# A change to a kernel

A Trainium2 kernel in raw Bass for eight cores. Each change is traced through the code before it is run; then its result is given, and at the end why.

## The inputs

From the reference program:

~~~python
kernel_name = 'mk_prb_d1_jaxref_1024_ba21f0'
def setup_inputs(seed: int = 0):
    np.random.seed(seed)
    _w = jnp.asarray
    def _L0_attn_setup():
        import jax, jax.numpy as jnp
        import numpy as np
        D_MODEL = 1024
        N_HEADS = 16
        HEAD_DIM = D_MODEL // N_HEADS
        ROPE_BASE = 10000.0
        def _rope_tables(T, dtype=jnp.float32):
            half = HEAD_DIM // 2
            inv_freq = 1.0 / ROPE_BASE ** (jnp.arange(0, HEAD_DIM, 2, dtype=jnp.float32) / HEAD_DIM)
            t = jnp.arange(T, dtype=jnp.float32)
            freqs = jnp.einsum('i,j->ij', t, inv_freq)
            return (jnp.cos(freqs).astype(dtype), jnp.sin(freqs).astype(dtype))
        def _apply_rotary(x, cos, sin):
            B, T, H, D = x.shape
            xr = x.reshape(B, T, H, D // 2, 2)
            x0, x1 = (xr[..., 0], xr[..., 1])
            c = cos[None, :, None, :]
            s = sin[None, :, None, :]
            out = jnp.stack([x0 * c - x1 * s, x0 * s + x1 * c], axis=-1)
            return out.reshape(B, T, H, D)
        key = jax.random.key(seed)
        ks = jax.random.split(key, 5)
        x = jax.random.normal(ks[0], (4, 1024, D_MODEL), dtype=jnp.float32)
        init = 1.0 / np.sqrt(D_MODEL)
        Wq = jax.random.uniform(ks[1], (D_MODEL, D_MODEL), jnp.float32, -init, init)
        Wk = jax.random.uniform(ks[2], (D_MODEL, D_MODEL), jnp.float32, -init, init)
        Wv = jax.random.uniform(ks[3], (D_MODEL, D_MODEL), jnp.float32, -init, init)
        Wo = jax.random.uniform(ks[4], (D_MODEL, D_MODEL), jnp.float32, -init, init)
        return {'x': x, 'Wq': Wq, 'Wk': Wk, 'Wv': Wv, 'Wo': Wo}
    _L0_attn_in = _L0_attn_setup()
    def _L0_ffn_setup():
        import jax, jax.numpy as jnp
        import numpy as np
        EMB_DIM = 1024
        HIDDEN = int(2 / 3 * 4 * EMB_DIM)
        NUM_EXPERTS = 8
        TOP_K = 2
        B, S = (4, 1024)
        key = jax.random.key(seed)
        ks = jax.random.split(key, 5)
        sc = 1.0 / np.sqrt(EMB_DIM)
        sh = 1.0 / np.sqrt(HIDDEN)
        return {'x': jax.random.normal(ks[0], (B, S, EMB_DIM), dtype=jnp.float32), 'Wg': jax.random.normal(ks[1], (NUM_EXPERTS, EMB_DIM), dtype=jnp.float32) * sc, 'W1': jax.random.normal(ks[2], (NUM_EXPERTS, HIDDEN, EMB_DIM), dtype=jnp.float32) * sc, 'W2': jax.random.normal(ks[3], (NUM_EXPERTS, HIDDEN, EMB_DIM), dtype=jnp.float32) * sc, 'W3': jax.random.normal(ks[4], (NUM_EXPERTS, EMB_DIM, HIDDEN), dtype=jnp.float32) * sh}
    _L0_ffn_in = _L0_ffn_setup()
    _d = {
        "L0_attn_x": _L0_attn_in["x"],
        "L0_attn_Wq": _L0_attn_in["Wq"],
        "L0_attn_Wk": _L0_attn_in["Wk"],
        "L0_attn_Wv": _L0_attn_in["Wv"],
        "L0_attn_Wo": _L0_attn_in["Wo"],
        "L0_ffn_Wg": _L0_ffn_in["Wg"],
        "L0_ffn_W1": _L0_ffn_in["W1"],
        "L0_ffn_W2": _L0_ffn_in["W2"],
        "L0_ffn_W3": _L0_ffn_in["W3"],
    }
    _x0 = _d["L0_attn_x"]
    _d["L0_attn_x"] = jax.random.normal(jax.random.fold_in(jax.random.key(seed), 1), (8, 2048, 1024), dtype=_x0.dtype)
    del _x0
    return _d
~~~

## The kernel

This version passes the check below. Parts that the changes do not touch are left out, as marked.

~~~python
import contextlib
import numpy as np
import concourse.bacc as bacc
import concourse.bass as bass
import concourse.mybir as mybir
from concourse.bass_utils import run_bass_kernel_spmd
F32 = mybir.dt.float32
BF16 = mybir.dt.bfloat16
I32 = mybir.dt.int32
AF = mybir.ActivationFunctionType
ALU = mybir.AluOpType
AX = mybir.AxisListType
T = 2048
D = 1024
KC = 8
NB = 16
NT = 4
NHP = 8
E = 8
HCH = 22
EPS = 1e-5
SCALE = 0.125
NBLK = 39
SLOTS = NBLK * 128
NPAIR = 20
NGRP = 5
HG = ((0, 6), (6, 12), (12, 17), (17, 22))
NQUAD = 10
NH = 8
NPT = 10
LAG = 2
A_XN = 0
A_QA = 32768
A_KA = 65536
A_V = 98304
A_AO = 131584
A_W = 164352
A_PT = 180736
A_C1 = 190976
A_TMP = 193536
A_KEEP = 211968
A_END = 212800
A_XW = 180736
A_RES = 188928
A_AOT = 197120
A_XG = 32768
# ... lines 47 to 49 left out
A_SCR = 202752
A_HQ = (194560, 129024, 200704)
A_CMB = 145408
def n_ch(q):
    return (q + 4) // 4
def groups_until(q, h):
    return sum(NH * n_ch(i) for i in range(q)) + h * n_ch(q)
def group_at(g):
    q = sum(groups_until(i, NH) <= g for i in range(NB))
    g -= groups_until(q, 0)
    return q, g // n_ch(q), g % n_ch(q)
def quad_blocks(q):
    return range(q * 4, min(q * 4 + 4, NBLK))
NPAIRS = HCH * NPAIR
NUNIT = 8 * NBLK
CH_HALF = sum(NH * n_ch(q) + 1 for q in range(NB))
GR_HALF = sum(NH * n_ch(q) for q in range(NB))
def build_nc():
# ... lines 68 to 70 left out
    wqk_l = dt("wqk_l", [2, 128, 8192], F32, kind="ExternalInput").ap()
# ... lines 72 to 86 left out
    mr_d = dt("mr_d", [2 * NB, NH, 256], BF16).ap()
    w3_b = dt("w3_b", [2, HCH, 128, 4096], BF16).ap()
    with contextlib.ExitStack() as ctx:
        en = ctx.enter_context
        base = (nc.sbuf_base + 31) // 32 * 32
        en(nc.sbuf_tensor("arena", [128, A_END], mybir.dt.uint8))
        def at(name, shape, dtype, off):
            return nc.alloc_sbuf_tensor_at(name, shape, dtype, offset=base + off)
# ... lines 95 to 109 left out
        qa = at("qa", [128, NH * T], BF16, A_QA)
        ka = at("ka", [128, NH * T], BF16, A_KA)
# ... lines 112 to 114 left out
        wqk = at("wqk", [128, 8192], BF16, A_W)
        wo = [at(f"wo{i}", [128, D], BF16, A_W + i * 2048) for i in range(NHP)]
        pt = [at(f"pt{i}", [128, 512], BF16, A_PT + i * 1024) for i in range(NPT)]
        tri = at("tri_s", [128, 256], BF16, A_C1)
        i128f = at("i128f", [128, 128], F32, A_C1 + 512)
        cmx = at("cmx", [128, 128], F32, A_C1 + 1024)
        nm = at("nm", [128, 32], F32, A_C1 + 1536)
        rinv = at("rinv", [128, 8], F32, A_C1 + 1664)
        mrow = at("mrow", [8, 256], BF16, A_C1 + 1728)
        i128b = at("i128b", [128, 128], BF16, A_KEEP)
# ... lines 125 to 146 left out
        pp = en(nc.psum_tensor("pp", [128, 4096], F32))
        def sem(n):
            return en(nc.semaphore(n))
        c_i128f, c_tri, c_wgr, c_rc = sem("c_i128f"), sem("c_tri"), sem("c_wgr"), sem("c_rc")
        c_ct, c_st, c_i128b = sem("c_ct"), sem("c_st"), sem("c_i128b")
        d_x = [sem(f"d_x{g}") for g in range(4)]
        d_wqk, d_wv = sem("d_wqk"), sem("d_wv")
        d_wo, d_zero, d_scat, d_xgT = sem("d_wo"), sem("d_zero"), sem("d_scat"), sem("d_xgT")
        d_mr, d_mw = sem("d_mr"), sem("d_mw")
        d_xw = (sem("d_xw0"), sem("d_xw1"))
        d_res = (sem("d_res0"), sem("d_res1"))
        d_w12 = (sem("d_w120"), sem("d_w121"))
# ... lines 159 to 169 left out
        g_zero, g_ones = sem("g_zero"), sem("g_ones")
# ... lines 171 to 175 left out
        p_qk, p_qt, p_v, p_s1, p_s2, p_pv = (sem("p_qk"), sem("p_qt"), sem("p_v"), sem("p_s1"),
                                             sem("p_s2"), sem("p_pv"))
        v_rps, v_rp, v_mx, v_nm, v_ao = sem("v_rps"), sem("v_rp"), sem("v_mx"), sem("v_nm"), sem("v_ao")
        a_qt, a_v, a_ex, a_aot = sem("a_qt"), sem("a_v"), sem("a_ex"), sem("a_aot")
# ... lines 180 to 184 left out
        qa_ht = qa[:].rearrange("p (h t) -> p h t", h=NH)
        ka_ht = ka[:].rearrange("p (h t) -> p h t", h=NH)
        va_bh = va[:].rearrange("p (b h c) -> p b h c", b=NB, h=16)
        ao_bh = ao[:].rearrange("p (b h c) -> p b h c", b=NB, h=16)
# ... lines 189 to 193 left out
        def _(e):
# ... lines 195 to 203 left out
            e.wait_ge(g_zero, 1)
            for j in range(NBLK):
                e.dma_start(xg[j * 128:(j + 1) * 128, :], zt[:]).then_inc(d_zero, 16)
            n_mx = 0
            for half in range(2):
                n_mx += NH * n_ch(0) + n_ch(1) + 1
                for qb in range(NB):
                    if qb > 0:
                        n_mx += (NH - 1) * n_ch(qb) + (n_ch(qb + 1) if qb + 1 < NB else 0) + 1
                    e.wait_ge(v_mx, n_mx)
                    e.dma_start(mr_d[half * NB + qb], mrow[:]).then_inc(d_mw, 16)
                    e.wait_ge(d_mw, 16 * (half * NB + qb + 1))
                    e.dma_start(qa_ht[64:66, :, qb * 128:(qb + 1) * 128],
                                mr_d[half * NB + qb].rearrange("h (r t) -> r h t", r=2)).then_inc(d_mr, 16)
            e.wait_ge(p_pv, 2 * GR_HALF)
            e.wait_ge(d_scat, 16 * 2 * NB)
            e.wait_ge(v_ao, 4 * NB)
            for b in range(2):
                e.dma_start(xw[b][:], x_in[b * 128:(b + 1) * 128, :]).then_inc(d_xw[b], 16)
# ... lines 223 to 244 left out
            e.wait_ge(p_h, NPAIRS)
            e.wait_ge(d_hst[0], 16 * HCH * NGRP // 2)
            e.wait_ge(d_hst[1], 16 * HCH * NGRP // 2)
            e.wait_ge(d_xgT, 16 * 8)
            n_quad = 0
            for h in range(2):
                for c0, c1 in HG:
                    for q in range(NQUAD):
                        w = len(quad_blocks(q)) * 128
                        ring = n_quad % 3
                        if n_quad >= 3:
                            po = n_quad - 3
                            e.wait_ge(p_y, (po // NQUAD) * NBLK + min((po % NQUAD) * 4 + 4, NBLK))
                        hv = hq[ring][:].rearrange("p (c t) -> p c t", c=6)
                        e.dma_start(hv[:, 0:c1 - c0, 0:w],
# ... lines 260 to 267 left out
        def _(e):
            e.memset(zt[:], 0.0).then_inc(g_zero, 1)
            e.dma_start(i128b[:], i128_in).then_inc(c_i128b, 16)
            e.dma_start(tri[:], tri_in).then_inc(c_tri, 16)
            for i in range(4):
                e.dma_start(wqk[:, i * 2048:(i + 1) * 2048],
                            wqk_l[0, :, i * 2048:(i + 1) * 2048]).then_inc(d_wqk, 16)
            e.wait_ge(v_xn, NB)
            e.wait_ge(a_xnr, NB)
            e.wait_ge(p_xt, NB)
            e.wait_ge(g_zero, 1)
            e.memset(ka[64:66, :], 1.0).then_inc(g_ones, 1)
            e.wait_ge(g_ones, 1)
            e.memset(va_bh[:, :, :, 64], 1.0).then_inc(g_ones, 1)
            e.wait_ge(v_rt, 1)
            e.wait_ge(d_zero, 16 * NBLK)
            for b in range(NB):
                for k in range(2):
                    e.indirect_dma_start(
                        xg[:, :], bass.IndirectOffsetOnAxis(ap=slots[:, k * NB + b:k * NB + b + 1], axis=0),
                        xnr[:, b * D:(b + 1) * D], None).then_inc(d_scat, 16)
            e.wait_ge(d_scat, 16 * 2 * NB)
            for i in range(4):
                e.dma_start(wv[:, i * 2048:(i + 1) * 2048],
                            wv_l[:, i * 2048:(i + 1) * 2048]).then_inc(d_wv, 16)
            e.wait_ge(p_qk, NB)
            for i in range(4):
                e.dma_start(wqk[:, i * 2048:(i + 1) * 2048],
                            wqk_l[1, :, i * 2048:(i + 1) * 2048]).then_inc(d_wqk, 16)
            for m in range(2 * HCH):
                h, c = m // HCH, m % HCH
                gh = sum(c >= c1 for _, c1 in HG)
                e.dma_start(w3_b[h, c], w3_l[h, c]).then_inc(d_cv[h * 4 + gh], 16)
            e.wait_ge(p_qk, 2 * NB)
            e.wait_ge(p_v, NB)
            for i in range(NHP):
                e.dma_start(wo[i][:], wo_r[i]).then_inc(d_wo, 16)
            for k in range(KC):
                e.dma_start(w12[0][k][:], w12_l[0, k]).then_inc(d_w12[0], 16)
            e.wait_ge(p_wo, 2 * NB)
            for c in range(1, HCH):
                if c >= 2:
                    e.wait_ge(p_h, NPAIR * (c - 1))
                for k in range(KC):
                    e.dma_start(w12[c % 2][k][:], w12_l[c, k]).then_inc(d_w12[c % 2], 16)
            e.wait_ge(d_y, 16 * NQUAD)
            e.wait_ge(a_ev, HCH * NGRP)
            for i in range(2):
                e.wait_ge(d_hst[i], 16 * HCH * NGRP // 2)
            for tb in range(NB):
                if tb >= 2:
                    e.wait_ge(d_out[tb % 2], 16 * (tb // 2))
                e.indirect_dma_start(ya[tb % 2][:], None, y_d[0][:, :], bass.IndirectOffsetOnAxis(
                    ap=slots[:, tb:tb + 1], axis=0)).then_inc(d_g[tb % 2], 16)
                e.indirect_dma_start(yb[tb % 2][:], None, y_d[0][:, :], bass.IndirectOffsetOnAxis(
                    ap=slots[:, NB + tb:NB + tb + 1], axis=0)).then_inc(d_g[tb % 2], 16)
            e.wait_ge(p_y, 7 * NBLK)
            e.wait_ge(d_y, 16 * 2 * NQUAD)
            for tb in range(NB):
                if tb >= 8:
                    e.wait_ge(d_out2[tb % 8], 16)
                e.indirect_dma_start(ya2[tb % 8][:], None, y_d[1][:, :], bass.IndirectOffsetOnAxis(
                    ap=slots[:, tb:tb + 1], axis=0)).then_inc(d_g2[tb % 8], 16)
                e.indirect_dma_start(yb2[tb % 8][:], None, y_d[1][:, :], bass.IndirectOffsetOnAxis(
                    ap=slots[:, NB + tb:NB + tb + 1], axis=0)).then_inc(d_g2[tb % 8], 16)
        @block.tensor
        def _(e):
            e.wait_ge(c_i128f, 16)
            e.wait_ge(c_wgr, 16)
            def gate(b):
                e.wait_ge(v_xnf, b + 1)
                for kc in range(KC):
                    r = e.matmul(pp[:, 3584 + b * 8:3592 + b * 8],
                                 xnf[b % 2][:, kc * 128:(kc + 1) * 128],
                                 wgr[:, kc * 8:(kc + 1) * 8], start=kc == 0, stop=kc == KC - 1)
                r.then_inc(p_gate, 1)
# ... lines 344 to 370 left out
            def head_transposes(half, b):
                m = half * NB + b
                e.wait_ge(v_rp, m + 1)
                if m > 0:
                    e.wait_ge(a_qt, m)
                for i in range(16):
                    tp = pp[:, (4 + i // 8) * 512:(5 + i // 8) * 512].bitcast(BF16)
                    r = e.transpose(tp[0:64, (i % 8) * 128:(i % 8 + 1) * 128],
                                    qkr[m % 2][:, i * 64:(i + 1) * 64], i128b[:])
                r.then_inc(p_qt, 1)
            def project_qk(half):
                e.wait_ge(d_wqk, 64 * (half + 1))
                for b in range(NB):
                    m = half * NB + b
                    if b >= 2:
                        e.wait_ge(v_rps, m - 1)
                    for n in range(2):
                        o = (m % 2) * 1024 + n * 512
                        for k in range(KC):
                            r = e.matmul(pp[:, o:o + 512],
                                         xn[:, k * T + b * 128:k * T + (b + 1) * 128],
                                         wqk[:, k * 1024 + n * 512:k * 1024 + (n + 1) * 512],
                                         start=k == 0, stop=k == KC - 1)
                    r.then_inc(p_qk, 1)
                    if b > 0:
                        head_transposes(half, b - 1)
                head_transposes(half, NB - 1)
# ... lines 398 to 411 left out
            for i in range(NBLK):
                e.reg_load(reg_e[i], tab[0:1, i:i + 1])
            n1 = 0
            n2 = 0
            npv = 0
            e.wait_ge(g_ones, 2)
            e.wait_ge(a_v, NB)
            def scores(q, h):
                nonlocal n1
                for c in range(n_ch(q)):
                    w = min(512, (q + 1) * 128 - c * 512)
                    last = c == n_ch(q) - 1
                    o = (n1 % 2) * 512
                    if n1 >= 2:
                        e.wait_ge(v_mx, n1 - 1)
                    r = e.matmul(pp[:, o:o + w], qa_ht[0:64, h, q * 128:(q + 1) * 128],
                                 ka_ht[0:64, h, c * 512:c * 512 + w], start=True, stop=not last)
                    if last:
                        r = e.matmul(pp[:, o + w - 128:o + w], i128b[:], tri[:, 0:128],
                                     start=False, stop=True)
                    r.then_inc(p_s1, 1)
                    n1 += 1
            def max_rows(half, q):
                nonlocal n1
                o = (n1 % 2) * 512
                e.wait_ge(v_nm, half * NB + q + 1)
                e.wait_ge(v_mx, n1 - 1)
                e.transpose(pp[0:8, o:o + 128], nm[:, (q % 4) * 8:(q % 4) * 8 + 8],
                            i128f[:]).then_inc(p_s1, 1)
                n1 += 1
            def weighted(half, g, q, h, c):
                nonlocal npv
                s = (half * NB + q) * 2 + h // 4
                if h % 4 == 0 and c == 0 and s >= 2:
                    e.wait_ge(v_ao, s - 1)
                e.wait_ge(a_ex, g + 1)
                o = (6 + s % 2) * 512 + (h % 4) * 65
                for kb in range(c * 4, min(c * 4 + 4, q + 1)):
                    r = e.matmul(pp[:, o:o + 65], pt[g % NPT][:, (kb - c * 4) * 128:(kb - c * 4 + 1) * 128],
                                 va_bh[:, kb, half * 8 + h, :], start=kb == 0, stop=kb == q)
                r.then_inc(p_pv, 1)
                npv += 1
            def turned(half, q, h):
                nonlocal n2
                for c in range(n_ch(q)):
                    o = (2 + n2 % 4) * 512
                    if n2 >= 4:
                        e.wait_ge(a_ex, n2 - 3)
                    for kb in range(c * 4, min(c * 4 + 4, q + 1)):
                        oo = o + (kb - c * 4) * 128
                        r = e.matmul(pp[:, oo:oo + 128], ka_ht[0:66, h, kb * 128:(kb + 1) * 128],
                                     qa_ht[0:66, h, q * 128:(q + 1) * 128], start=True, stop=kb != q)
                        if kb == q:
                            r = e.matmul(pp[:, oo:oo + 128], i128b[:], tri[:, 128:256],
                                         start=False, stop=True)
                    r.then_inc(p_s2, 1)
                    n2 += 1
                    lag = n2 - 1 - LAG
                    if lag >= half * GR_HALF:
                        weighted(half, lag, *group_at(lag - half * GR_HALF))
            for half in range(2):
                if half == 1:
                    e.wait_ge(v_mx, CH_HALF)
                    e.wait_ge(a_ex, GR_HALF)
                    project_qk(1)
                    e.wait_ge(v_rps, 2 * NB)
                e.wait_ge(a_qt, (half + 1) * NB)
                for h in range(NH):
                    scores(0, h)
                for h in range(NH):
                    scores(1, h)
                    if h == 0:
                        max_rows(half, 0)
                for q in range(NB):
                    e.wait_ge(d_mr, 16 * (half * NB + q + 1))
                    for h in range(NH):
                        if q + 2 < NB:
                            scores(q + 2, h)
                        if h == 0 and q + 1 < NB:
                            max_rows(half, q + 1)
                        turned(half, q, h)
                for g in range((half + 1) * GR_HALF - LAG, (half + 1) * GR_HALF):
                    weighted(half, g, *group_at(g - half * GR_HALF))
            e.wait_ge(d_wo, 16 * NHP)
            e.wait_ge(v_mx, 2 * CH_HALF)
            def rows_out(b):
                e.wait_ge(a_aot, b + 1)
                if b >= 2:
                    e.wait_ge(v_wo, 2 * (b - 1))
                for n in range(2):
                    o = (b % 2) * 1024 + n * 512
                    for hp in range(NHP):
                        r = e.matmul(pp[:, o:o + 512], aot[b % 2][:, hp * 128:(hp + 1) * 128],
                                     wo[hp][:, n * 512:(n + 1) * 512],
                                     start=hp == 0, stop=hp == NHP - 1)
                    r.then_inc(p_wo, 1)
            e.wait_ge(a_ex, 2 * GR_HALF)
            for b in range(NB):
                e.wait_ge(v_ao, 2 * NB + 2 * (b + 1))
                if b >= 2:
                    e.wait_ge(a_aot, b - 1)
                tp = pp[:, (4 + b % 2) * 512:(5 + b % 2) * 512].bitcast(BF16)
                for hp in range(NHP):
                    r = e.transpose(tp[:, hp * 128:(hp + 1) * 128],
                                    ao[:, b * D + hp * 128:b * D + (hp + 1) * 128], i128b[:])
                r.then_inc(p_aot, 1)
                if b > 0:
# ... lines 519 to 523 left out
            def transposes(n):
                c, pi = n // NPAIR, n % NPAIR
                g = n // 4
                if pi % 4 == 0 and g >= 2:
                    e.wait_ge(a_ev, g - 1)
                e.wait_ge(v_hid, n + 1)
                tp = pp[:, (4 + g % 2) * 512:(5 + g % 2) * 512].bitcast(BF16)
                for j in range(min(2, NBLK - pi * 2)):
                    o = (pi % 4) * 256 + j * 128
                    r = e.transpose(tp[:, o:o + 128], hid[n % 4][:, j * 128:(j + 1) * 128], i128b[:])
                r.then_inc(p_tp, 1)
# ... lines 535 to 555 left out
            transposes(NPAIRS - 1)
            e.wait_ge(a_ev, HCH * NGRP)
            e.wait_ge(v_hid, NPAIRS)
            for h in range(2):
# ... lines 560 to 582 left out
        def _(e):
            def rows(b):
                e.wait_ge(v_xn, b + 1)
                e.copy(xnr[:, b * D:(b + 1) * D], xt[b][:]).then_inc(a_xnr, 1)
            def cols(b):
                e.wait_ge(v_xnf, b + 1)
                e.copy(xn_kt[:, :, b * 128:(b + 1) * 128],
                       xnf[b % 2][:].rearrange("p (k t) -> p k t", k=KC)).then_inc(a_xn, 1)
# ... lines 591 to 604 left out
            def head_evicts(half, b):
                m = half * NB + b
                e.wait_ge(p_qt, m + 1)
                tq = pp[0:64, 2048:2560].bitcast(BF16).rearrange("p (h t) -> p h t", h=NH)
                tk = pp[0:64, 2560:3072].bitcast(BF16).rearrange("p (h t) -> p h t", h=NH)
                e.activation(qa_ht[0:64, :, b * 128:(b + 1) * 128], tq, AF.Copy, scale=SCALE)
                e.copy(ka_ht[0:64, :, b * 128:(b + 1) * 128], tk).then_inc(a_qt, 1)
            n2 = 0
            for half in range(2):
                if half == 1:
                    e.wait_ge(p_s2, GR_HALF)
                    e.wait_ge(p_s1, CH_HALF)
                for b in range(NB):
                    head_evicts(half, b)
# ... lines 619 to 621 left out
                        o = (b % 2) * 1024
                        e.copy(va_bh[:, b, :, 0:64],
                               pp[:, o:o + 1024].rearrange("p (h c) -> p h c", h=16)).then_inc(a_v, 1)
                for q in range(NB):
                    for h in range(NH):
                        for c in range(n_ch(q)):
                            w = min(512, (q + 1) * 128 - c * 512)
                            e.wait_ge(p_s2, n2 + 1)
                            if n2 >= NPT:
                                e.wait_ge(p_pv, n2 - NPT + 1)
                            o = (2 + n2 % 4) * 512
                            e.activation(pt[n2 % NPT][:, 0:w], pp[:, o:o + w], AF.Exp).then_inc(a_ex, 1)
                            n2 += 1
            for b in range(NB):
                e.wait_ge(p_aot, b + 1)
# ... lines 637 to 640 left out
            def evict(g):
                w = min(1024, SLOTS - (g % NGRP) * 1024)
                e.wait_ge(p_tp, g * 4 + 4)
                if g >= 2:
                    e.wait_ge(d_hst[g % 2], 16 * (g // 2))
                tp = pp[:, (4 + g % 2) * 512:(5 + g % 2) * 512].bitcast(BF16)
                e.copy(hst[g % 2][:, 0:w], tp[:, 0:w]).then_inc(a_ev, 1)
# ... lines 648 to 659 left out
            def store_y(h, q):
                blks = quad_blocks(q)
                e.wait_ge(v_y, (h * 4 + 3) * NBLK + blks[-1] + 1)
                e.dma_start(y_d[h][blks[0] * 128:(blks[-1] + 1) * 128, :]
                            .rearrange("(j p) n -> p j n", p=128),
                            yac_jn[:, blks[0]:blks[-1] + 1, :]).then_inc(d_y, 16)
            def load_w3(i):
                h, (c0, c1) = i // 4, HG[i % 4]
                e.wait_ge(d_cv[i], 16 * (c1 - c0))
                for cc in range(c0, c1):
                    e.dma_start(w3[i % 2][cc - c0][:], w3_b[h, cc]).then_inc(d_w3[i % 2], 16)
            e.wait_ge(p_h, NPAIRS)
            e.wait_ge(a_ev, HCH * NGRP)
            for i in range(2):
                e.wait_ge(d_hst[i], 16 * HCH * NGRP // 2)
            load_w3(1)
            for i in range(2, 5):
# ... lines 677 to 708 left out
        def _(e):
            n_step = 0
            def step(r):
                nonlocal n_step
                n_step += 1
                r.then_inc(v_step, 1)
                e.wait_ge(v_step, n_step)
            mv = lnst[:, 0:32].rearrange("p (b s) -> p b s", s=2)
            def stats(g):
                e.wait_ge(d_x[g], 16 * 4)
                for b in range(g * 4, g * 4 + 4):
                    e.bn_stats(bns[:, b * 12:b * 12 + 6], xt[b][:, 0:512])
                    r = e.bn_stats(bns[:, b * 12 + 6:b * 12 + 12], xt[b][:, 512:1024])
                step(r)
                for b in range(g * 4, g * 4 + 4):
                    r = e.bn_aggr(lnst[:, b * 2:b * 2 + 2], bns[:, b * 12:b * 12 + 12])
                step(r)
                e.tensor_scalar(lnst[:, 48 + g * 4:52 + g * 4], mv[:, g * 4:g * 4 + 4, 1], EPS, None,
                                ALU.add).then_inc(v_var, 1)
            def norm(g):
                e.wait_ge(a_sd, g + 1)
                step(e.reciprocal(lnst[:, 64 + g * 4:68 + g * 4], lnst[:, 32 + g * 4:36 + g * 4]))
                step(e.scalar_tensor_tensor(lnst[:, 80 + g * 4:84 + g * 4], mv[:, g * 4:g * 4 + 4, 0],
                                            -1.0, lnst[:, 64 + g * 4:68 + g * 4], ALU.mult, ALU.mult))
                for b in range(g * 4, g * 4 + 4):
                    e.tensor_scalar(xt[b][:], xt[b][:], lnst[:, 64 + b:65 + b], lnst[:, 80 + b:81 + b],
                                    ALU.mult, ALU.add).then_inc(v_xn, 1)
            def gather_cols(b):
                e.wait_ge(p_xt, b + 1)
                if b >= 2:
                    e.wait_ge(p_gate, b - 1)
                    e.wait_ge(a_xn, b - 1)
                o = (b % 2) * 1024
                e.tensor_copy(xnf[b % 2][:], pp[:, o:o + 1024]).then_inc(v_xnf, 1)
# ... lines 743 to 749 left out
            def be(i):
                return rt[i][:, 0:128].rearrange("p (b e) -> p b e", e=8)
            def cb(a):
                return a.unsqueeze(2).to_broadcast([128, NB, 8])
# ... lines 754 to 806 left out
            def rope(half):
                for b in range(NB):
                    m = half * NB + b
                    ps = pp[:, (m % 2) * 1024:(m % 2) * 1024 + 1024]
                    cs = cst[:, b * 32:(b + 1) * 32].unsqueeze(1).to_broadcast([128, 32, 32])
                    sn = snt[:, b * 64:(b + 1) * 64].rearrange("p (s f) -> p s f", s=2)
                    pg = ps.rearrange("p (g s f) -> p g s f", g=16, s=2)
                    tg = t2[:].rearrange("p (g s f) -> p g s f", g=16, s=2)
                    e.wait_ge(p_qk, m + 1)
                    e.tensor_tensor(t1[:].rearrange("p (g f) -> p g f", g=32),
                                    ps.rearrange("p (g f) -> p g f", g=32), cs, ALU.mult)
                    for s in range(2):
                        r = e.tensor_tensor(tg[:, :, s, :], pg[:, :, 1 - s, :],
                                            sn[:, s, :].unsqueeze(1).to_broadcast([128, 16, 32]), ALU.mult)
                    r.then_inc(v_rps, 1)
                    e.wait_ge(v_rps, m + 1)
                    if m >= 2:
                        e.wait_ge(p_qt, m - 1)
                    e.tensor_tensor(qkr[m % 2][:], t1[:], t2[:], ALU.add).then_inc(v_rp, 1)
                    e.wait_ge(v_rp, m + 1)
            n1 = 0
            cm_hc = cmx[:].rearrange("p (s h c) -> p s h c", s=4, h=NH)
            def maxima(q, h):
                nonlocal n1
                for c in range(n_ch(q)):
                    w = min(512, (q + 1) * 128 - c * 512)
                    o = (n1 % 2) * 512
                    e.wait_ge(p_s1, n1 + 1)
                    e.reduce_max(cm_hc[:, q % 4, h, c:c + 1], pp[:, o:o + w], axis=AX.X).then_inc(v_mx, 1)
                    n1 += 1
            def neg_max(q):
                e.wait_ge(v_mx, n1)
                e.reduce_max(nm[:, (q % 4) * 8:(q % 4) * 8 + 8], cm_hc[:, q % 4, :, 0:n_ch(q)],
                             axis=AX.X, negate=True).then_inc(v_nm, 1)
            def max_rows(half, q):
                nonlocal n1
                o = (n1 % 2) * 512
                e.wait_ge(p_s1, n1 + 1)
                if half * NB + q >= 1:
                    e.wait_ge(d_mw, 16 * (half * NB + q))
                step(e.tensor_copy(mrow[0:8, 0:128], pp[0:8, o:o + 128]))
                e.tensor_tensor(mrow[0:8, 128:256], pp[0:8, o:o + 128], mrow[0:8, 0:128],
                                ALU.subtract).then_inc(v_mx, 1)
                n1 += 1
            def attended(half, q, s):
                u = (half * NB + q) * 2 + s
                e.wait_ge(p_pv, half * GR_HALF + groups_until(q, s * 4 + 4))
                o = (6 + u % 2) * 512
                ps = pp[:, o:o + 260].rearrange("p (h c) -> p h c", h=4)
                step(e.reciprocal(rinv[:, 0:4], ps[:, :, 64]))
                e.tensor_tensor(ao_bh[:, q, half * 8 + s * 4:half * 8 + s * 4 + 4, :], ps[:, :, 0:64],
                                rinv[:, 0:4].unsqueeze(2).to_broadcast([128, 4, 64]),
                                ALU.mult).then_inc(v_ao, 1)
                e.wait_ge(v_ao, u + 1)
            for half in range(2):
                rope(half)
                for h in range(NH):
                    maxima(0, h)
                neg_max(0)
                for h in range(NH):
                    maxima(1, h)
                    if h == 0:
                        max_rows(half, 0)
                neg_max(1)
                for q in range(NB):
                    for h in range(NH):
                        if q + 2 < NB:
                            maxima(q + 2, h)
                        if h == 0 and q + 1 < NB:
                            max_rows(half, q + 1)
                        if h == 2 and q > 0:
                            attended(half, q - 1, 1)
                        if h == 6:
                            attended(half, q, 0)
                    if q + 2 < NB:
                        neg_max(q + 2)
                attended(half, NB - 1, 1)
            for b in range(NB):
                e.wait_ge(d_xw[b % 2], 16 * (b // 2 + 1))
# ... lines 886 to 903 left out
            def combine(tb):
                p = tb % 2
                e.wait_ge(d_rb[p], 16 * (tb // 2 + 1))
                e.wait_ge(d_g[p], 32 * (tb // 2 + 1))
                step(e.scalar_tensor_tensor(ya[p][:], ya[p][:], gts[:, tb:tb + 1], rb[p][:],
                                            ALU.mult, ALU.add))
                e.scalar_tensor_tensor(ya[p][:], yb[p][:], gts[:, 16 + tb:17 + tb], ya[p][:],
                                       ALU.mult, ALU.add).then_inc(v_cmb, 1)
# ... lines 912 to 938 left out
def _moving(w):
    return np.ascontiguousarray(w.T.reshape(8, 128, -1).transpose(1, 0, 2)).reshape(128, -1)
def _pairs_apart(w):
    return w.reshape(16, 32, 2, 1024).transpose(0, 2, 1, 3).reshape(1024, 1024)
def kernel(L0_attn_x, L0_attn_Wq, L0_attn_Wk, L0_attn_Wv, L0_attn_Wo,
# ... lines 944 to 954 left out
    wqk_l = np.stack([_moving(np.concatenate([Wqp[h * 512:(h + 1) * 512], Wkp[h * 512:(h + 1) * 512]]))
                      for h in range(2)])
# ... lines 957 to 959 left out
    HPAD = HCH * 128
# ... lines 961 to 983 left out
    tri = np.ascontiguousarray(np.concatenate([trineg, trineg.T], 1))
    rc = np.zeros((128, 560), np.float32)
    rc[:, 0:128] = np.tile(8.0 - np.arange(8), 16)[None, :]
    rc[:, 128:256] = np.tile(128.0 * np.arange(16), 8)[None, :]
# ... lines 988 to 1000 left out
~~~

## The check

Each version is built for the chip and then run in the instruction-level simulator with its race detector on. The run must end, and the outputs must be finite and agree with the reference within bounds. A version can fail by a data race, a semaphore race, a deadlock, NaN or inf, wrong values, a read of memory that it has not written, or a refusal by the build. The simulator fills memory that was never written with NaN and refuses most reads of bytes that still belong to an earlier tile.

## Change 1, to the kernel above

~~~diff
--- before.py
+++ after.py
@@ -29,6 +29,11 @@
 NH = 8
 NPT = 10
 LAG = 2
+ONES2 = float(np.array([0x3F803F80], np.uint32).view(np.float32)[0])
+AHEAD = 3
+ORDER = (1, 3, 6, 9, 12, 15, 14, 13, 11, 10, 8, 7, 5, 4, 2, 0)
+NC_EARLY = 12
+NC_HALF = (0, 0, 1, 1, 1, 2, 1, 2, 1, 1, 1, 1, 1, 1, 0, 0)
 A_XN = 0
 A_QA = 32768
 A_KA = 65536
@@ -50,14 +55,14 @@
 A_SCR = 202752
 A_HQ = (194560, 129024, 200704)
 A_CMB = 145408
-def n_ch(q):
-    return (q + 4) // 4
-def groups_until(q, h):
-    return sum(NH * n_ch(i) for i in range(q)) + h * n_ch(q)
+def n_ch(p):
+    return (ORDER[p] + 4) // 4 if p < NB else 0
+def groups_until(p, h):
+    return sum(NH * n_ch(i) for i in range(p)) + h * n_ch(p)
 def group_at(g):
-    q = sum(groups_until(i, NH) <= g for i in range(NB))
-    g -= groups_until(q, 0)
-    return q, g // n_ch(q), g % n_ch(q)
+    p = sum(groups_until(i, NH) <= g for i in range(NB))
+    g -= groups_until(p, 0)
+    return p, g // n_ch(p), g % n_ch(p)
 def quad_blocks(q):
     return range(q * 4, min(q * 4 + 4, NBLK))
 NPAIRS = HCH * NPAIR
@@ -152,7 +157,7 @@
         d_x = [sem(f"d_x{g}") for g in range(4)]
         d_wqk, d_wv = sem("d_wqk"), sem("d_wv")
         d_wo, d_zero, d_scat, d_xgT = sem("d_wo"), sem("d_zero"), sem("d_scat"), sem("d_xgT")
-        d_mr, d_mw = sem("d_mr"), sem("d_mw")
+        d_mr, d_mw, d_qz = sem("d_mr"), sem("d_mw"), sem("d_qz")
         d_xw = (sem("d_xw0"), sem("d_xw1"))
         d_res = (sem("d_res0"), sem("d_res1"))
         d_w12 = (sem("d_w120"), sem("d_w121"))
@@ -204,17 +209,19 @@
             e.wait_ge(g_zero, 1)
             for j in range(NBLK):
                 e.dma_start(xg[j * 128:(j + 1) * 128, :], zt[:]).then_inc(d_zero, 16)
-            n_mx = 0
             for half in range(2):
-                n_mx += NH * n_ch(0) + n_ch(1) + 1
-                for qb in range(NB):
-                    if qb > 0:
-                        n_mx += (NH - 1) * n_ch(qb) + (n_ch(qb + 1) if qb + 1 < NB else 0) + 1
-                    e.wait_ge(v_mx, n_mx)
-                    e.dma_start(mr_d[half * NB + qb], mrow[:]).then_inc(d_mw, 16)
-                    e.wait_ge(d_mw, 16 * (half * NB + qb + 1))
+                if half == 1:
+                    e.wait_ge(p_s2, GR_HALF)
+                    e.dma_start(qa[64:66, :], qa[66:68, :]).then_inc(d_qz, 16)
+                for p in range(NB):
+                    e.wait_ge(v_mx, half * CH_HALF + groups_until(p, NH) + n_ch(p + 1) + p + 1)
+                    e.dma_start(mr_d[half * NB + p], mrow[:]).then_inc(d_mw, 16)
+                    e.wait_ge(d_mw, 16 * (half * NB + p + 1))
+                    if half == 1 and p == 0:
+                        e.wait_ge(d_qz, 16)
+                    qb = ORDER[p]
                     e.dma_start(qa_ht[64:66, :, qb * 128:(qb + 1) * 128],
-                                mr_d[half * NB + qb].rearrange("h (r t) -> r h t", r=2)).then_inc(d_mr, 16)
+                                mr_d[half * NB + p].rearrange("h (r t) -> r h t", r=2)).then_inc(d_mr, 16)
             e.wait_ge(p_pv, 2 * GR_HALF)
             e.wait_ge(d_scat, 16 * 2 * NB)
             e.wait_ge(v_ao, 4 * NB)
@@ -276,8 +283,10 @@
             e.wait_ge(a_xnr, NB)
             e.wait_ge(p_xt, NB)
             e.wait_ge(g_zero, 1)
-            e.memset(ka[64:66, :], 1.0).then_inc(g_ones, 1)
+            e.memset(qa[64:128, :].bitcast(F32), 0.0).then_inc(g_ones, 1)
             e.wait_ge(g_ones, 1)
+            e.memset(ka[64:128, :].bitcast(F32), ONES2).then_inc(g_ones, 1)
+            e.wait_ge(g_ones, 2)
             e.memset(va_bh[:, :, :, 64], 1.0).then_inc(g_ones, 1)
             e.wait_ge(v_rt, 1)
             e.wait_ge(d_zero, 16 * NBLK)
@@ -290,14 +299,31 @@
             for i in range(4):
                 e.dma_start(wv[:, i * 2048:(i + 1) * 2048],
                             wv_l[:, i * 2048:(i + 1) * 2048]).then_inc(d_wv, 16)
-            e.wait_ge(p_qk, NB)
-            for i in range(4):
-                e.dma_start(wqk[:, i * 2048:(i + 1) * 2048],
-                            wqk_l[1, :, i * 2048:(i + 1) * 2048]).then_inc(d_wqk, 16)
-            for m in range(2 * HCH):
+            def cast_w3(m):
                 h, c = m // HCH, m % HCH
                 gh = sum(c >= c1 for _, c1 in HG)
                 e.dma_start(w3_b[h, c], w3_l[h, c]).then_inc(d_cv[h * 4 + gh], 16)
+            m = 0
+            for half in range(2):
+                if half == 0:
+                    for _ in range(NC_EARLY):
+                        cast_w3(m)
+                        m += 1
+                    e.wait_ge(p_qk, NB)
+                    for i in range(4):
+                        e.dma_start(wqk[:, i * 2048:(i + 1) * 2048],
+                                    wqk_l[1, :, i * 2048:(i + 1) * 2048]).then_inc(d_wqk, 16)
+                else:
+                    e.wait_ge(p_s2, GR_HALF)
+                    for _ in range(2 * HCH - NC_EARLY - 2 * sum(NC_HALF)):
+                        cast_w3(m)
+                        m += 1
+                for p in range(NB):
+                    if NC_HALF[p] > 0:
+                        e.wait_ge(d_mr, 16 * (half * NB + min(p + 2, NB - 1) + 1))
+                    for _ in range(NC_HALF[p]):
+                        cast_w3(m)
+                        m += 1
             e.wait_ge(p_qk, 2 * NB)
             e.wait_ge(p_v, NB)
             for i in range(NHP):
@@ -414,34 +440,35 @@
             n1 = 0
             n2 = 0
             npv = 0
-            e.wait_ge(g_ones, 2)
+            e.wait_ge(g_ones, 3)
             e.wait_ge(a_v, NB)
-            def scores(q, h):
+            def scores(p, h, c):
                 nonlocal n1
-                for c in range(n_ch(q)):
-                    w = min(512, (q + 1) * 128 - c * 512)
-                    last = c == n_ch(q) - 1
-                    o = (n1 % 2) * 512
-                    if n1 >= 2:
-                        e.wait_ge(v_mx, n1 - 1)
-                    r = e.matmul(pp[:, o:o + w], qa_ht[0:64, h, q * 128:(q + 1) * 128],
-                                 ka_ht[0:64, h, c * 512:c * 512 + w], start=True, stop=not last)
-                    if last:
-                        r = e.matmul(pp[:, o + w - 128:o + w], i128b[:], tri[:, 0:128],
-                                     start=False, stop=True)
-                    r.then_inc(p_s1, 1)
-                    n1 += 1
-            def max_rows(half, q):
+                q = ORDER[p]
+                w = min(512, (q + 1) * 128 - c * 512)
+                last = c == n_ch(p) - 1
+                o = (n1 % 3) * 512
+                if n1 >= 3:
+                    e.wait_ge(v_mx, n1 - 2)
+                r = e.matmul(pp[:, o:o + w], qa_ht[:, h, q * 128:(q + 1) * 128],
+                             ka_ht[:, h, c * 512:c * 512 + w], start=True, stop=not last)
+                if last:
+                    r = e.matmul(pp[:, o + w - 128:o + w], i128b[:], tri[:, 0:128],
+                                 start=False, stop=True)
+                r.then_inc(p_s1, 1)
+                n1 += 1
+            def max_rows(half, p):
                 nonlocal n1
-                o = (n1 % 2) * 512
-                e.wait_ge(v_nm, half * NB + q + 1)
-                e.wait_ge(v_mx, n1 - 1)
-                e.transpose(pp[0:8, o:o + 128], nm[:, (q % 4) * 8:(q % 4) * 8 + 8],
+                o = (n1 % 3) * 512
+                e.wait_ge(v_nm, half * NB + p + 1)
+                e.wait_ge(v_mx, n1 - 2)
+                e.transpose(pp[0:8, o:o + 128], nm[:, (p % 4) * 8:(p % 4) * 8 + 8],
                             i128f[:]).then_inc(p_s1, 1)
                 n1 += 1
-            def weighted(half, g, q, h, c):
+            def weighted(half, g, p, h, c):
                 nonlocal npv
-                s = (half * NB + q) * 2 + h // 4
+                q = ORDER[p]
+                s = (half * NB + p) * 2 + h // 4
                 if h % 4 == 0 and c == 0 and s >= 2:
                     e.wait_ge(v_ao, s - 1)
                 e.wait_ge(a_ex, g + 1)
@@ -451,45 +478,47 @@
                                  va_bh[:, kb, half * 8 + h, :], start=kb == 0, stop=kb == q)
                 r.then_inc(p_pv, 1)
                 npv += 1
-            def turned(half, q, h):
+            def turned(half, p, h, c):
                 nonlocal n2
-                for c in range(n_ch(q)):
-                    o = (2 + n2 % 4) * 512
-                    if n2 >= 4:
-                        e.wait_ge(a_ex, n2 - 3)
-                    for kb in range(c * 4, min(c * 4 + 4, q + 1)):
-                        oo = o + (kb - c * 4) * 128
-                        r = e.matmul(pp[:, oo:oo + 128], ka_ht[0:66, h, kb * 128:(kb + 1) * 128],
-                                     qa_ht[0:66, h, q * 128:(q + 1) * 128], start=True, stop=kb != q)
-                        if kb == q:
-                            r = e.matmul(pp[:, oo:oo + 128], i128b[:], tri[:, 128:256],
-                                         start=False, stop=True)
-                    r.then_inc(p_s2, 1)
-                    n2 += 1
-                    lag = n2 - 1 - LAG
-                    if lag >= half * GR_HALF:
-                        weighted(half, lag, *group_at(lag - half * GR_HALF))
+                q = ORDER[p]
+                o = (3 + n2 % 3) * 512
+                if n2 >= 3:
+                    e.wait_ge(a_ex, n2 - 2)
+                for kb in range(c * 4, min(c * 4 + 4, q + 1)):
+                    oo = o + (kb - c * 4) * 128
+                    r = e.matmul(pp[:, oo:oo + 128], ka_ht[:, h, kb * 128:(kb + 1) * 128],
+                                 qa_ht[:, h, q * 128:(q + 1) * 128], start=True, stop=kb != q)
+                    if kb == q:
+                        r = e.matmul(pp[:, oo:oo + 128], i128b[:], tri[:, 128:256],
+                                     start=False, stop=True)
+                r.then_inc(p_s2, 1)
+                n2 += 1
+                lag = n2 - 1 - LAG
+                if lag >= half * GR_HALF:
+                    weighted(half, lag, *group_at(lag - half * GR_HALF))
             for half in range(2):
                 if half == 1:
                     e.wait_ge(v_mx, CH_HALF)
                     e.wait_ge(a_ex, GR_HALF)
                     project_qk(1)
                     e.wait_ge(v_rps, 2 * NB)
+                    e.wait_ge(d_qz, 16)
                 e.wait_ge(a_qt, (half + 1) * NB)
-                for h in range(NH):
-                    scores(0, h)
-                for h in range(NH):
-                    scores(1, h)
-                    if h == 0:
-                        max_rows(half, 0)
-                for q in range(NB):
-                    e.wait_ge(d_mr, 16 * (half * NB + q + 1))
+                for i in range(-AHEAD, NB):
+                    p = i + AHEAD
+                    n_t = n_ch(i) if i >= 0 else 0
+                    if i >= 0:
+                        e.wait_ge(d_mr, 16 * (half * NB + i + 1))
                     for h in range(NH):
-                        if q + 2 < NB:
-                            scores(q + 2, h)
-                        if h == 0 and q + 1 < NB:
-                            max_rows(half, q + 1)
-                        turned(half, q, h)
+                        if h == 0 and p == NB:
+                            max_rows(half, NB - 1)
+                        for c in range(max(n_ch(p), n_t)):
+                            if c < n_ch(p):
+                                scores(p, h, c)
+                                if h == 0 and p > 0 and c == n_ch(p) - 1:
+                                    max_rows(half, p - 1)
+                            if c < n_t:
+                                turned(half, i, h, c)
                 for g in range((half + 1) * GR_HALF - LAG, (half + 1) * GR_HALF):
                     weighted(half, g, *group_at(g - half * GR_HALF))
             e.wait_ge(d_wo, 16 * NHP)
@@ -507,7 +536,7 @@
                     r.then_inc(p_wo, 1)
             e.wait_ge(a_ex, 2 * GR_HALF)
             for b in range(NB):
-                e.wait_ge(v_ao, 2 * NB + 2 * (b + 1))
+                e.wait_ge(v_ao, 4 * NB)
                 if b >= 2:
                     e.wait_ge(a_aot, b - 1)
                 tp = pp[:, (4 + b % 2) * 512:(5 + b % 2) * 512].bitcast(BF16)
@@ -622,14 +651,14 @@
                         o = (b % 2) * 1024
                         e.copy(va_bh[:, b, :, 0:64],
                                pp[:, o:o + 1024].rearrange("p (h c) -> p h c", h=16)).then_inc(a_v, 1)
-                for q in range(NB):
+                for p in range(NB):
                     for h in range(NH):
-                        for c in range(n_ch(q)):
-                            w = min(512, (q + 1) * 128 - c * 512)
+                        for c in range(n_ch(p)):
+                            w = min(512, (ORDER[p] + 1) * 128 - c * 512)
                             e.wait_ge(p_s2, n2 + 1)
                             if n2 >= NPT:
                                 e.wait_ge(p_pv, n2 - NPT + 1)
-                            o = (2 + n2 % 4) * 512
+                            o = (3 + n2 % 3) * 512
                             e.activation(pt[n2 % NPT][:, 0:w], pp[:, o:o + w], AF.Exp).then_inc(a_ex, 1)
                             n2 += 1
             for b in range(NB):
@@ -826,60 +855,55 @@
                     e.wait_ge(v_rp, m + 1)
             n1 = 0
             cm_hc = cmx[:].rearrange("p (s h c) -> p s h c", s=4, h=NH)
-            def maxima(q, h):
+            def maxima(p, h):
                 nonlocal n1
-                for c in range(n_ch(q)):
-                    w = min(512, (q + 1) * 128 - c * 512)
-                    o = (n1 % 2) * 512
+                for c in range(n_ch(p)):
+                    w = min(512, (ORDER[p] + 1) * 128 - c * 512)
+                    o = (n1 % 3) * 512
                     e.wait_ge(p_s1, n1 + 1)
-                    e.reduce_max(cm_hc[:, q % 4, h, c:c + 1], pp[:, o:o + w], axis=AX.X).then_inc(v_mx, 1)
+                    e.reduce_max(cm_hc[:, p % 4, h, c:c + 1], pp[:, o:o + w], axis=AX.X).then_inc(v_mx, 1)
                     n1 += 1
-            def neg_max(q):
+            def neg_max(p):
                 e.wait_ge(v_mx, n1)
-                e.reduce_max(nm[:, (q % 4) * 8:(q % 4) * 8 + 8], cm_hc[:, q % 4, :, 0:n_ch(q)],
+                e.reduce_max(nm[:, (p % 4) * 8:(p % 4) * 8 + 8], cm_hc[:, p % 4, :, 0:n_ch(p)],
                              axis=AX.X, negate=True).then_inc(v_nm, 1)
-            def max_rows(half, q):
+            def max_rows(half, p):
                 nonlocal n1
-                o = (n1 % 2) * 512
+                o = (n1 % 3) * 512
                 e.wait_ge(p_s1, n1 + 1)
-                if half * NB + q >= 1:
-                    e.wait_ge(d_mw, 16 * (half * NB + q))
+                if half * NB + p >= 1:
+                    e.wait_ge(d_mw, 16 * (half * NB + p))
                 step(e.tensor_copy(mrow[0:8, 0:128], pp[0:8, o:o + 128]))
                 e.tensor_tensor(mrow[0:8, 128:256], pp[0:8, o:o + 128], mrow[0:8, 0:128],
                                 ALU.subtract).then_inc(v_mx, 1)
                 n1 += 1
-            def attended(half, q, s):
-                u = (half * NB + q) * 2 + s
-                e.wait_ge(p_pv, half * GR_HALF + groups_until(q, s * 4 + 4))
+            def attended(half, p, s):
+                u = (half * NB + p) * 2 + s
+                e.wait_ge(p_pv, half * GR_HALF + groups_until(p, s * 4 + 4))
                 o = (6 + u % 2) * 512
                 ps = pp[:, o:o + 260].rearrange("p (h c) -> p h c", h=4)
-                step(e.reciprocal(rinv[:, 0:4], ps[:, :, 64]))
-                e.tensor_tensor(ao_bh[:, q, half * 8 + s * 4:half * 8 + s * 4 + 4, :], ps[:, :, 0:64],
-                                rinv[:, 0:4].unsqueeze(2).to_broadcast([128, 4, 64]),
+                ri = rinv[:, (u % 2) * 4:(u % 2) * 4 + 4]
+                if u >= 2:
+                    e.wait_ge(v_ao, u - 1)
+                step(e.reciprocal(ri, ps[:, :, 64]))
+                e.tensor_tensor(ao_bh[:, ORDER[p], half * 8 + s * 4:half * 8 + s * 4 + 4, :], ps[:, :, 0:64],
+                                ri.unsqueeze(2).to_broadcast([128, 4, 64]),
                                 ALU.mult).then_inc(v_ao, 1)
-                e.wait_ge(v_ao, u + 1)
             for half in range(2):
                 rope(half)
-                for h in range(NH):
-                    maxima(0, h)
-                neg_max(0)
-                for h in range(NH):
-                    maxima(1, h)
-                    if h == 0:
-                        max_rows(half, 0)
-                neg_max(1)
-                for q in range(NB):
+                for i in range(-AHEAD, NB):
+                    p = i + AHEAD
                     for h in range(NH):
-                        if q + 2 < NB:
-                            maxima(q + 2, h)
-                        if h == 0 and q + 1 < NB:
-                            max_rows(half, q + 1)
-                        if h == 2 and q > 0:
-                            attended(half, q - 1, 1)
-                        if h == 6:
-                            attended(half, q, 0)
-                    if q + 2 < NB:
-                        neg_max(q + 2)
+                        if p < NB:
+                            maxima(p, h)
+                        if h == 0 and 0 < p <= NB:
+                            max_rows(half, p - 1)
+                        if h == 2 and i > 0:
+                            attended(half, i - 1, 1)
+                        if h == 6 and i >= 0:
+                            attended(half, i, 0)
+                    if p < NB:
+                        neg_max(p)
                 attended(half, NB - 1, 1)
             for b in range(NB):
                 e.wait_ge(d_xw[b % 2], 16 * (b // 2 + 1))
~~~

### Trace

1. Hunks in order.
 - Constants: ONES2, AHEAD, ORDER, NC_EARLY and NC_HALF are added; `n_ch`, `groups_until` and `group_at` take a position `p`.
 - Semaphore `d_qz` is added.
 - Sync queue: new `v_mx` thresholds, a copy `qa[66:68]` to `qa[64:66]` at half 1, and the destination block becomes `ORDER[p]`.
 - GpSimd: `qa[64:128]` is zeroed, `ka[64:128]` is set to ones, and `g_ones` reaches 3; the w3 casts are spread, paced by `d_mr`.
 - PE: `scores` uses banks 0-2, `turned` banks 3-5, K becomes 128, the run-ahead becomes 3; the output rows wait for `v_ao` 64.
 - ScalarE: banks 3-5.
 - VectorE: the same rings and order, `rinv` in two halves, the closing `v_ao` wait moved.

2. ORDER and counts. ORDER holds each of 0..15 once. With ORDER[0]=1, `n_ch(0)`=1; ORDER[5]=15 gives 4; `n_ch(16)`=0. CH_HALF and GR_HALF sum over a permutation, so their totals stay. `group_at` walks p, then h, then c, and `turned` issues in that order. The casts number 12 + 14 + (44-12-28 = 4) + 14 = 44 = 2*HCH. These close.

3. Do the `n1` sequences of PE and VectorE agree? PE at p=1, h=0: `scores(1,0,0)`, then `max_rows(half, 0)` at `c == n_ch(p) - 1`, then h=1. VectorE: `maxima(1,0)`, then `max_rows(half, p - 1)`. At p=16 both emit only `max_rows(15)`. Beyond that, nothing. The sync threshold for p=0 is 8 + n_ch(1) + 1 = 10: eight scores, one of p=1, one row. At p=15 it equals CH_HALF. Agreed.

4. PSUM rings. Score n1 writes bank n1%3 after `v_mx >= n1 - 2`, so entry n1-3 has been read. `turned` n2 writes bank 3+n2%3 after `a_ex >= n2 - 2`, so entry n2-3 has been read. Banks 6 and 7 stay with `weighted`, gated by `v_ao >= s-1`. At half 1 `project_qk(1)` reuses banks 0-5 after `v_mx >= CH_HALF` and `a_ex >= GR_HALF`; the scores then wait for `v_rps` 32 and `a_qt` 32. No bank is shared by two unordered engines.

5. Padding rows: who writes them before K=128 reads them? GpSimd memsets rows 64-127 of both tensors, and PE waits `g_ones` 3. The fp32 pattern 0x3F803F80 is two bf16 ones. Zero times one adds nothing to the scores; rows 64 and 65 carry the maxima for `turned`. The memset follows `v_xn`, `a_xnr` and `p_xt`. Whether another early tensor shares qa's upper rows is left out (partly left out: kernel).

6. Rows 64:66 at half 1: are they zero when the scores read them? Sync waits `p_s2 >= GR_HALF`, issues the copy, and PE waits `d_qz` 16 before half 1's scores. Half 0's row writes are finished, because PE waited for `d_mr` 256 before its last `turned`. The p=0 row write waits `d_qz`. Within a half, block ORDER[p] is overwritten only after `v_mx` covers all scores of p. Values hold.

7. Deadlock over the longer run-ahead? VectorE stops after `maxima(p,2)` for all of position i-1's `p_pv`. That needs `turned` index G(i)+1, at latest h=1 when n_ch(i)=1, and PE issues that before `scores(p,2)`. For `attended(i,0)` after `maxima(p,6)`, index G+4n+1 lies at h=5 or earlier. The `v_ao` waits in `weighted` need attended units that come after scores already issued. No cycle. GpSimd's `d_mr` waits block only casts and later loads; the half-1 wqk load is issued before them.

8. `rinv` and the removed `v_ao` wait. Unit u uses columns 4*(u%2) and waits `v_ao >= u - 1`, so unit u-2 has read them. `step` orders the reciprocal before its use. The output rows wait for all 64 units, as ORDER requires. `nm` and `cmx` slots p%4 return four positions later, after `max_rows(p)` has waited for the transpose that read them.

9. `d_mr`: how many of its DMAs can be in flight at a PE wait? Before the change, `max_rows(half, q + 1)` was issued inside iteration q, after `wait_ge(d_mr, 16 * (half * NB + q + 1))`. Row DMA q+1 therefore could not start before row DMA q had landed: one in flight.
 Now iteration i issues `max_rows(half, i + 2)`, having waited only for DMA i. First trips, half 0:
 - i=-2: `max_rows(0)`, then sync issues row DMA 0.
 - i=-1: `max_rows(1)` with no `d_mr` wait, then sync issues row DMA 1.
 - i=0: PE waits `d_mr >= 16`.

10. Does another line order DMA 0 before DMA 1? Sync waits `v_mx`, issues the mrow store, waits `d_mw`, and issues the row DMA; it never waits on `d_mr`. VectorE's `max_rows` waits `d_mw`, which counts the store to DRAM and not the load back into qa. GpSimd waits on `d_mr` but gates neither queue here. So row DMAs 0 and 1 can both be adding to `d_mr` when PE tests 16.
 Middle trip: at i=7 PE waits 128 with DMAs 7 and 8 possibly open. The last trip, i=15, has only DMA 15 open, so its total is exact. GpSimd's wait for 16*(p+3) meets the same mixture.

11. Does the shared SP queue order the two? The Trainium skill's DMA page says completion is not FIFO per issuing engine, and that with two DMAs sharing one semaphore a later one's increments can fill the count of an earlier one. On HWDGE the unused engines' part of the 16 is even written at once, and these transfers touch two partitions. So PE's 16 can be met partly by DMA 1 while rows 64:66 of block ORDER[0] are still landing. The `turned` read of that block then loses its order against the write too; the wait is the origin.

12. Do other changed semaphores share the flaw? `d_mw` is waited in full after each store. `d_qz` has one DMA. `d_cv` is waited for a group's total. `d_wqk` gets its second four only after `p_qk` 16, which PE reaches after waiting for the first 64. Only `d_mr` is waited at intermediate counts with a successor open.

13. Weighing. Rings, counts, zero padding and `rinv` hold, and no wait cycle appears. The fault is the three-ahead order, which leaves two row loads open on `d_mr`. A few microseconds normally separate the loads, since a DRAM store sits between them, so values would likely come out right; but no line imposes the order, and a race detector judges by order. The forecast is a semaphore race at PE's `d_mr` wait, most likely for the first position. The remaining doubt is whether the detector takes one queue's DMAs as ordered.

Verdict before the run: it fails with a semaphore race (chance of passing: 30 in 100).

### Result

The version failed with a semaphore race.

~~~text
SemaphoreRace: PE (I-2773) waits for semaphore $117 d_mr >= 16, which can be met by SP (I-270) (incremented it to 16) and also by SP (I-274) (incremented it to 32): on hardware the wait may pass after either.
~~~

## Trying a fix

Steps 9 to 11 found this: PE I-2773 is the `d_mr >= 16` wait, SP I-270 row load 0 and I-274 row load 1. SP must wait for the previous load before issuing the next, which also covers GpSimd's waits and keeps the three-ahead order.

~~~diff
--- before.py
+++ after.py
@@ -220,4 +220,6 @@
                     if half == 1 and p == 0:
                         e.wait_ge(d_qz, 16)
+                    if half * NB + p >= 1:
+                        e.wait_ge(d_mr, 16 * (half * NB + p))
                     qb = ORDER[p]
                     e.dma_start(qa_ht[64:66, :, qb * 128:(qb + 1) * 128],
~~~

Load p now starts only after 16*(half*NB+p), so its increments follow every one that an earlier threshold counted, on PE and GpSimd alike. Half 1 continues from 256. SP waits only for a load that it has already issued, so no wait cycle arises, and no count changes. The remaining risk is a second fault hidden so far, such as the wider memset of `qa` meeting a tensor placed in left-out lines, or a later ordering in half 1. Chance of passing: 84 in 100.

The patched version passed the check.

The run confirms that SP's added wait ends the race and that the wider memset and the second half raise no other fault in the check; the patched version was not run on a chip. The patch cures the fault: a load's increments now follow all counted ones. It gives up the overlap of two row loads; the next `mrow` store may still overlap a load. Casts, zero padding and `AHEAD = 3` stay.

## Why change 1 failed

The rule comes from the message: a wait that two different increments can each meet is a race. An uncounted increment is safe when it is ordered after the wait or after the counted ones. Before the change, `max_rows(half, q + 1)` came after iteration q's `d_mr` wait, so the first of these held. After it, load 1's increments were ordered after neither; the patch makes the second hold.

The DMA page says two DMAs in flight on one semaphore can pass the wait early. By its rule a slowest dimension of 2 gives k = 2, so 14 counts arrive at once and two open loads give 28. A chip could read rows 64:66 stale, though the DRAM store between the loads makes that narrow; not run.

The trace in hindsight. The forecast was right, and by the right cause. Steps 9 to 11 decided it. Recounted and holding: 44 casts, the threshold 10 at p=0, wait 128 at i=7 with loads 7 and 8 possibly open, and the exact total 256 at i=15. Step 10 is wrong that only load 15 is open there: loads 14 and 15 are both issued before the wait for 240 at i=14, which the two can meet together, so load 14 may be open as well. The total 256 is exact because half 1's first load cannot be issued before that wait. Step 8 is loose on `cmx`: the transpose reads only `nm`, while `cmx` is read earlier by `neg_max`, on the same engine that rewrites it; the order it claims still holds. Step 13's doubt whether the detector takes one queue's DMAs as ordered is settled for the increments of these two loads on `d_mr`: it does not. Its remark that values would likely come out right is a guess; not run. Step 5 left the early contents of qa's upper rows to unseen lines; the patched version, which keeps that memset, passed.

To carry over. When a change deepens run-ahead, count how many DMAs on one semaphore can be issued before each intermediate wait. If a successor's increments are ordered neither after that wait nor after the increments it counts, the wait no longer identifies its transfer, even on one issuing queue. A successor may be open at the wait if it was issued only after the counted ones had arrived, as in the patch.
